# A change to a kernel

A Trainium2 kernel in raw Bass. Each change is traced through the code before it is run; then its result is given, and at the end why.

## The inputs

From the reference program:

~~~python
kernel_name = 'mk_hybrid_d1_jaxref_r8_48e9aa'
~~~

The reference program's inputs, by name, type and shape:

~~~text
L0_attn_a_x: float32 [1, 2048, 128]
L0_attn_a_w_qkv: float32 [128, 384]
L0_attn_a_w_out: float32 [128, 128]
L0_attn_a_b_out: float32 [128]
L0_attn_b_Wq: float32 [128, 128]
L0_attn_b_bq: float32 [128]
L0_attn_b_Wk: float32 [128, 128]
L0_attn_b_bk: float32 [128]
L0_attn_b_Wv: float32 [128, 128]
L0_attn_b_bv: float32 [128]
L0_attn_b_Wo: float32 [128, 128]
L0_attn_b_bo: float32 [128]
L0_attn_b_projection: float32 [16, 32, 8]
L0_ffn_Wqkv: float32 [6, 128, 3072]
L0_ffn_q_scale: float32 [6, 64]
L0_ffn_k_scale: float32 [6, 64]
L0_ffn_Wo: float32 [6, 1024, 128]
L0_ffn_ln_g: float32 [6, 128]
L0_ffn_ln_b: float32 [6, 128]
L0_ffn_W1: float32 [6, 128, 682]
L0_ffn_b1: float32 [6, 682]
L0_ffn_W2: float32 [6, 341, 128]
L0_ffn_b2: float32 [6, 128]
~~~

## The kernel

This version passes the check below. Parts that the changes do not touch are left out, as marked.

~~~python
from contextlib import ExitStack, contextmanager
import numpy as np
import concourse.bass as bass
from concourse import mybir
F32 = mybir.dt.float32
BF16 = mybir.dt.bfloat16
ALU = mybir.AluOpType
ACT = mybir.ActivationFunctionType
AX = mybir.AxisListType
P = 128
D = 128
N = 2048
NT = N // P
DEPTH = 6
HEADS = 16
DH = 64
INNER = HEADS * DH
WINDOW = 32
BLK = 32
NB = P // BLK
KEYS = BLK + WINDOW
PAIRS = HEADS // 2
# ... lines 23 to 30 left out
AD = D // HEADS
HQ = 4
# ... lines 33 to 35 left out
def host_tables():
    f = np.float32
    half = np.arange(0, DH, 2, dtype=f)
    inv_freq = (f(1.0) / np.power(f(10000.0), half / f(DH))).astype(f)
# ... lines 40 to 42 left out
    base = ((half + f(0.4 * DH)) / f(1.4 * DH)).astype(f)
# ... lines 44 to 48 left out
    sign = np.where(np.arange(DH) < DH // 2, f(-1), f(1))
    qk_scale = f(8.0)
    rope = np.stack([cos * scale * qk_scale, sign * sin * scale * qk_scale, cos * inv, sign * sin * inv])
    rope = rope.astype(f).reshape(4, NT, P, DH).transpose(2, 0, 1, 3)
    q = np.arange(P) % BLK
    c = np.arange(KEYS)
# ... lines 55 to 57 left out
    start = np.where(np.arange(P)[:, None] % DH < BLK, first, rest)
# ... lines 59 to 88 left out
def softmax_attention(nc, tag, x_in, w_qkv, w_out, b_out, consts, x_out, xf, xa):
    with ExitStack() as ctx:
        sems = []
        def sb(name, shape, dt=F32):
            return ctx.enter_context(nc.sbuf_tensor(f"{tag}_{name}", shape, dt))
        def sem(name):
            sems.append(ctx.enter_context(nc.semaphore(f"{tag}_{name}")))
            return sems[-1]
        ps_s = [ctx.enter_context(nc.psum_tensor(f"{tag}_scores{i}", [P, 512], F32)) for i in range(3)]
        ps_max = [ctx.enter_context(nc.psum_tensor(f"{tag}_max{i}", [P, 512], F32)) for i in range(3)]
        ps_o = ctx.enter_context(nc.psum_tensor(f"{tag}_sums", [P, 512], F32))
# ... lines 100 to 102 left out
        wqkv = sb("wqkv", [P, 3 * D])
# ... lines 104 to 135 left out
        pe_xT, act_xT, pe_qkv, act_qk, act_v = sem("pe_xT"), sem("act_xT"), sem("pe_qkv"), sem("act_qk"), sem("act_v")
# ... lines 137 to 143 left out
        pe_aT, act_aT, pe_y, pl_xb, dv_y = sem("pe_aT"), sem("act_aT"), sem("pe_y"), sem("pl_xb"), sem("dv_y")
        own = {e: sem(f"own_{e}") for e in ("pool",)}
        PASS, STEPS = 4 * NT, 2 * NT
# ... lines 147 to 160 left out
        def of(g):
            return slice(g * GT, g * GT + GT)
# ... lines 163 to 172 left out
        def _(sp):
# ... lines 174 to 176 left out
            sp.dma_start(wqkv[:], w_qkv).then_inc(ld_c, 16)
# ... lines 178 to 190 left out
        def _(pool):
# ... lines 192 to 232 left out
            def head(h, u):
                if exists(h, 1) and u != 0:
                    pool.wait_ge(pe_pv, NT * h + 2).then_inc(own["pool"], 1)
                    put_v(h + 1, (u + 1) % 2)
                if exists(h, 2):
                    pool.wait_ge(pe_second, 2 * h + 2).then_inc(own["pool"], 1)
# ... lines 239 to 253 left out
        def _(act):
            act.sem_inc(act_ex, AHEAD)
            def put_xT(g):
                act.wait_ge(pe_xT, g + 1)
                if g >= 2:
                    act.wait_ge(pe_qkv, g - 1)
                act.copy(xnT[:, g % 2, :, :], ps_t[:].rearrange("p (s q) -> p s q", s=GT)).then_inc(act_xT, 1)
            put_xT(0)
            for g in range(NG):
                if g + 1 < NG:
                    put_xT(g + 1)
                act.wait_ge(pe_qkv, g + 1)
# ... lines 266 to 282 left out
            def head(h, u):
                for n in range(STEPS):
# ... lines 285 to 300 left out
            for g in range(NG):
# ... lines 302 to 304 left out
                act.copy(aoT[:, g % 2, :, :], ps_t[:].rearrange("p (s q) -> p s q", s=GT)).then_inc(act_aT, 1)
        @block.vector
        def _(dve):
# ... lines 308 to 355 left out
            def negate(h, p):
# ... lines 357 to 359 left out
                for i in range(3):
                    dve.wait_ge(dv_neg, 3 * h + (i + 1))
                    at = stack[:, p, 0, :, 72 + i]
                    dve.tensor_copy(at, neg[:, i, :]).then_inc(dv_negp, 1)
                    if i < 2:
                        dve.wait_ge(dv_negp, 3 * h + (i + 1))
                        dve.tensor_tensor(neg[:, i + 1, :], neg[:, i, :], at, ALU.subtract).then_inc(dv_neg, 1)
            def sums(h):
                dve.wait_ge(pe_pv, NT * h + (NT + 2))
                dve.tensor_copy(osum[:], ps_o[:]).then_inc(dv_os, 1)
            def outputs(h):
# ... lines 371 to 375 left out
                at = ao[:, :, h * AD:h * AD + AD] if isinstance(h, int) else ao[:, :, bass.ds(h * AD, AD)]
                dve.tensor_tensor(at.rearrange("p (g s) d -> p g s d", g=NG), both[:, :, :, 0:AD],
                                  by_tile.unsqueeze(3).broadcast_to([P, NG, GT, AD]), ALU.mult).then_inc(dv_ao, 1)
            def head(h, u):
                for n in range(STEPS):
# ... lines 381 to 409 left out
        def _(pe):
            pe.sem_inc(pe_pv, 2)
            def transpose_x(g):
                pe.wait_ge(dv_xn, g + 1)
                if g:
                    pe.wait_ge(act_xT, g)
# ... lines 416 to 420 left out
            for g in range(NG):
                if g + 1 < NG:
                    transpose_x(g + 1)
                pe.wait_ge(act_xT, g + 1)
                if g:
                    pe.wait_ge(act_v, g)
                for s in range(GT):
                    last = pe.matmul(quarter[s][:, 0:3 * D], xnT[:, g % 2, s, :], wqkv[:], start=True, stop=True)
                last.then_inc(pe_qkv, 1)
# ... lines 430 to 461 left out
            def values(h, p, kt):
# ... lines 463 to 465 left out
                for g in range(NG):
                    last = pe.matmul(ps_o[VW * g:VW * g + VW, :], v_head[:, p, kt, :], pex[:, kt % 2, g, :],
                                     start=(kt == 0), stop=(kt == NT - 1), tile_position=(0, VW * g))
# ... lines 469 to 476 left out
            def head(h, u):
                pe.wait_ge(act_second, 2 * h + 2)
                pe.wait_ge(pl_vh, h + 1)
                for n in range(STEPS):
# ... lines 481 to 516 left out
            for g in range(NG + 1):
                if g < NG:
                    if g:
                        pe.wait_ge(act_aT, g)
# ... lines 521 to 523 left out
                if g >= 1:
                    pe.wait_ge(act_aT, g)
# ... lines 526 to 528 left out
def local_stack(nc, tag, w, consts, xf, xa):
    with ExitStack() as ctx:
        sems, per_layer, ahead = [], {}, {}
        def sb(name, shape, dt=F32):
            return ctx.enter_context(nc.sbuf_tensor(f"{tag}_{name}", shape, dt))
        def sem(name, each=0, start=0):
            s = ctx.enter_context(nc.semaphore(f"{tag}_{name}"))
            sems.append(s)
            per_layer[s.num], ahead[s.num] = each, start
            return s
        def upto(s, L, n, by=1):
            return L * per_layer[s.num] + (n * by + (by + ahead[s.num]))
        def bank(i, n=1):
            return ctx.enter_context(nc.psum_tensor(f"{tag}_bank{i}", [P, n, 512], F32))
# ... lines 543 to 546 left out
        ps_qk = banks[0:2]
# ... lines 548 to 550 left out
        ps_o = ps_po[:, :, 2 * P:3 * P]
# ... lines 552 to 555 left out
        wqkv = sb("wqkv", [P, 3 * INNER])
# ... lines 557 to 563 left out
        qk_scales = sb("qk_scales", [P, 2, DH])
        rope0 = sb("rope0", [P, 4, NT, DH])
        rope = sb("rope", [P, 4, NT, DH])
        mask = sb("mask", [P, 2, 2 * KEYS])
        mask_bf = sb("mask_bf", [P, 2, 2 * KEYS], BF16)
# ... lines 569 to 572 left out
        xT = sb("xT", [P, 2, P])
        sq = sb("sq", [P, 2, 512])
        ss = sb("ss", [P, 2, 8])
        rn = sb("rn", [P, 2, 8])
        qh = sb("qh", [P, 2, 512])
        t1 = sb("t1", [P, 2, 512])
        t2 = sb("t2", [P, 2, 512])
        qr = sb("qr", [P, 2, 512])
        qT = sb("qT", [P, PAIRS, P])
        kT = sb("kT", [P, PAIRS, WINDOW + P])
        vt = sb("vt", [P, 2, INNER])
        vw = sb("vw", [P, 2, NB, PAIRS // 2 * P])
        nmx = sb("nmx", [P, 2, 4])
        ex = sb("ex", [P, 2, 4, KEYS])
        sm = sb("sm", [P, 2, 4])
        rd = sb("rd", [P, 2, 4])
        pn = sb("pn", [P, 2, 4, KEYS])
        pT = sb("pT", [P, 2, 2, P])
        aT = sb("aT", [P, 2, PAIRS, P])
        xr = sb("xr", [P, 2, D])
        fx = sb("fx", [P, 2, FT, D])
        fxs = sb("fxs", [P, 2, FT, D])
        fy = sb("fy", [P, 2, FT, D])
        st6 = sb("st6", [P, 2, FT, 6])
        mv = sb("mv", [P, 2, FT, 2])
        var = sb("var", [P, 2, FT])
        rstd = sb("rstd", [P, 2, FT])
        xn = sb("xn", [P, 2, FT, D])
        xnT = sb("xnT", [P, 2, FQ])
        gl = sb("gl", [P, 2, 3, FQ])
        ag = sb("ag", [P, 2, 3, FQ])
        STEPS = 4 * NT
        ld_ident, ld_rope, ld_mask, zeroed, act_const = (sem("ld_ident"), sem("ld_rope"), sem("ld_mask"), sem("zeroed"),
                                                          sem("act_const"))
        ld_wqkv, ld_scales, ld_wo, ld_wf = sem("ld_wqkv", 16), sem("ld_scales", 32), sem("ld_wo", 16), sem("ld_wf", 13 * 16)
        ld_x = [sem(f"ld_x{p}", 32 * NT // 2) for p in range(2)]
        ld_r = [sem(f"ld_r{p}", 16 * NT // 2) for p in range(2)]
        ld_vw = [sem(f"ld_vw{p}", 160 * NT // 2, 160) for p in range(2)]
        ld_f = [sem(f"ld_f{p}", 16 * NF // 2) for p in range(2)]
        ld_fs = [sem(f"ld_fs{p}", 32 * NF // 2) for p in range(2)]
        st_a, st_f = sem("st_a", 16 * NT, 32), sem("st_f", 16 * NF, 16 * NF)
        pe_xT, act_xT, pe_Wo, dv_y = sem("pe_xT", NT, 2), sem("act_xT", NT), sem("pe_Wo", NT, 2), sem("dv_y", NT, 4)
        pe_v, act_v = sem("pe_v", 2 * NT, 3), sem("act_v", 2 * NT, 1)
        pe_qkv, act_sq, dv_ssq = sem("pe_qkv", STEPS), sem("act_sq", STEPS), sem("dv_ssq", STEPS, 2)
        pl_rn, dv_qh, dv_t2, pl_qr = (sem("pl_rn", STEPS, 2), sem("dv_qh", STEPS, 2),
                                             sem("dv_t2", STEPS), sem("pl_qr", STEPS, 2))
# ... lines 619 to 625 stand in the diff
        pl_b2, pe_fT, act_fT, pe_out, dv_fy = (sem("pl_b2", NF), sem("pe_fT", NF, 2), sem("act_fT", NF, 1), sem("pe_out", NF, 2),
                                               sem("dv_fy", NF, 2))
        pe_h, act_gelu, dv_ag = sem("pe_h", 3 * NF, 6), sem("act_gelu", 3 * NF), sem("dv_ag", 3 * NF, 6)
        own = {e: sem(f"own_{e}") for e in ("pe", "dve", "pool", "sp")}
        def real(t, c, lag):
            return not isinstance(t, int) or 0 <= 4 * t + c - lag < STEPS
        def layer(eng, body, group, L, last):
            for t in range(3):
                body(L, t, t % 2)
            with eng.Fori(0, (NT - 6) // 2) as i:
                for q in range(2):
                    body(L, 2 * i + (3 + q), (3 + q) % 2)
            for t in range(NT - 3, NT):
                body(L, t, t % 2)
            for t in range(NT, NT + 3):
                if t < last:
                    body(L, t, t % 2)
                if t < NT + 2:
                    group(L, t - NT, t % 2)
            groups(eng, group, L)
        def groups(eng, body, L):
            for m in range(2, NF + 3):
                body(L, m, m % 2)
        def row(t):
            return slice(t, t + 1) if isinstance(t, int) else bass.ds(t, 1)
        def rows(dram, first, n):
            return dram[bass.ds(first, n), :]
        KIND = [0, 1, 0, 1]
        HALF = [0, 0, 1, 1]
        block = ctx.enter_context(clearing(nc, sems))
        def load_xs(eng, L, t, p):
            eng.wait_ge(st_f, upto(st_f, L - 1, t >> 1, 16))
            eng.dma_start(xs[:, p, 0:64], rows(xf, t * P + 1, P)[:, 0:64]).then_inc(ld_x[p], 16)
            eng.dma_start(xs[:, p, 64:128], rows(xf, t * P, P)[:, 64:128]).then_inc(ld_x[p], 16)
        @block.sync
        def _(sp):
            for s in (st_a, st_f, ld_vw[0], ld_vw[1]):
                sp.sem_inc(s, ahead[s.num])
            def load_wqkv(layer):
                sp.dma_start(wqkv[:], w["Wqkv"][bass.ds(layer, 1), :, :].rearrange("l d n -> (l d) n")).then_inc(ld_wqkv, 16)
            def load_scales(layer):
                for n, name in enumerate(("q_scale", "k_scale")):
                    sp.dma_start(qk_scales[:, n, :], w[name][bass.ds(layer, 1), :].broadcast_to([P, DH])).then_inc(ld_scales, 16)
            def load_wo(layer):
# ... lines 670 to 680 left out
            def tile(L, t, q):
                known = isinstance(t, int)
                if not known or 0 <= t - 1 < NT:
                    sp.wait_ge(act_v, upto(act_v, L, 2 * t - 1)).then_inc(own["sp"], 1)
                    sp.wait_ge(pe_o, upto(pe_o, L, 4 * t - 9))
                    p = 1 - q
                    for jj in range(2):
                        k, cols = KEYS * jj, slice(512 * jj, 512 * jj + 512)
                        sp.dma_start(vw[k:k + WINDOW, p, 0, :], vt[P - WINDOW:P, 1 - p, cols]).then_inc(ld_vw[p], 16)
                        sp.dma_start(vw[k + WINDOW:k + KEYS, p, 0, :], vt[0:BLK, p, cols]).then_inc(ld_vw[p], 16)
                        for blk in range(1, NB):
                            r = BLK * blk - WINDOW
                            sp.dma_start(vw[k:k + KEYS, p, blk, :], vt[r:r + KEYS, p, cols]).then_inc(ld_vw[p], 16)
                if not known or t + 2 < NT:
                    sp.wait_ge(pe_xT, upto(pe_xT, L, t)).then_inc(own["sp"], 1)
                    load_xs(sp, L, t + 2, q)
                if known and t == NT:
                    sp.wait_ge(pe_qkv, upto(pe_qkv, L, STEPS - 1)).then_inc(own["sp"], 1)
                    sp.wait_ge(pl_rope, upto(pl_rope, L, 5)).then_inc(own["sp"], 1)
# ... lines 700 to 703 left out
                if not known or 0 <= t - 3 < NT:
                    sp.wait_ge(dv_y, upto(dv_y, L, t - 3)).then_inc(own["sp"], 1)
                    sp.wait_ge(st_a, upto(st_a, L, t - 4, 16)).then_inc(own["sp"], 1)
                    sp.dma_start(rows(xa, (t - 3) * P + 1, P), xr[:, 1 - q, :]).then_inc(st_a, 16)
                if not known or 0 <= t - 2 < NT:
                    sp.wait_ge(st_a, upto(st_a, L, t - 4, 16)).then_inc(own["sp"], 1)
                    sp.dma_start(xr[:, q, :], rows(xf, (t - 2) * P + 1, P)).then_inc(ld_r[q], 16)
            def load_shifted(L, m, q):
                sp.wait_ge(dv_xn, upto(dv_xn, L, m - 2)).then_inc(own["sp"], 1)
                sp.wait_ge(st_a, upto(st_a, L, 2 * m + 1, 16)).then_inc(own["sp"], 1)
# ... lines 714 to 716 left out
            def group(L, m, q):
                known = isinstance(m, int)
                if not known or m + 2 < NF:
                    load_shifted(L, m + 2, q)
                if not known or 0 <= m - 1 < NF:
                    sp.wait_ge(dv_fy, upto(dv_fy, L, m - 3)).then_inc(own["sp"], 1)
                    sp.dma_start(fx[:, 1 - q, :, :],
                                 rows(xa, (m - 1) * FQ + 1, FQ).rearrange("(s p) d -> p s d", p=P)).then_inc(ld_f[1 - q], 16)
                if not known or m >= 3:
                    sp.wait_ge(dv_fy, upto(dv_fy, L, m - 3)).then_inc(own["sp"], 1)
# ... lines 727 to 729 left out
                if known and m == 2:
                    sp.wait_ge(pe_Wo, upto(pe_Wo, L, NT - 1)).then_inc(own["sp"], 1)
                    load_wo((L + 1) % DEPTH)
                if known and m == NF - 2:
                    for p in range(2):
                        sp.wait_ge(pe_xT, upto(pe_xT, L, NT - 2 + p)).then_inc(own["sp"], 1)
                        load_xs(sp, L + 1, p, p)
                if known and m == NF + 1:
                    sp.wait_ge(pe_out, upto(pe_out, L, NF - 1)).then_inc(own["sp"], 1)
                    sp.wait_ge(pl_b2, upto(pl_b2, L, NF - 1)).then_inc(own["sp"], 1)
# ... lines 740 to 760 left out
        def _(pool):
# ... lines 762 to 765 left out
            def fold_rope(n, kind):
                pool.wait_ge(ld_scales, upto(ld_scales, n, 0, 32))
                whole = qk_scales[:, kind, :].unsqueeze(1).broadcast_to([P, NT, DH])
                halves = qk_scales[:, kind, :].rearrange("p (a b) -> p a b", a=2)[:, ::-1, :]
                pool.tensor_tensor(rope[:, 2 * kind, :, :], rope0[:, 2 * kind, :, :], whole, ALU.mult).then_inc(pl_rope, 1)
                for a in range(2):
                    sl = slice(a * 32, a * 32 + 32)
# ... lines 773 to 775 left out
            def tile(L, t, q):
                for c in range(4):
                    n, b = 4 * t + c, c % 2
                    if real(t, c, 0):
                        pool.wait_ge(dv_ssq, upto(dv_ssq, L, n)).then_inc(own["pool"], 1)
                        pool.wait_ge(dv_qh, upto(dv_qh, L, n - 2))
                        pool.tensor_tensor(rn[:, b, :], ss[:, b, :], minus_half[:], ALU.pow).then_inc(pl_rn, 1)
                    if real(t, c, 1):
                        pool.wait_ge(dv_t2, upto(dv_t2, L, n - 1))
                        pool.wait_ge(pe_qkT, upto(pe_qkT, L, n - 3))
                        pool.tensor_tensor(qr[:, 1 - b, :], t1[:, 1 - b, :], t2[:, 1 - b, :], ALU.add).then_inc(pl_qr, 1)
            def inverse_std(L, m, q):
                pool.wait_ge(dv_mv, upto(dv_mv, L, m)).then_inc(own["pool"], 1)
                pool.tensor_scalar(var[:, q, :], mv[:, q, :, 1], 1e-5, None, ALU.add).then_inc(pl_var, 1)
                pool.wait_ge(pl_var, upto(pl_var, L, m))
                pool.tensor_tensor(rstd[:, q, :], var[:, q, :], minus_half[:, 0:FT], ALU.pow).then_inc(pl_rstd, 1)
            def group(L, m, q):
                known = isinstance(m, int)
                if known and m == 0:
                    inverse_std(L, 0, 0)
                if not known or m + 1 < NF:
                    inverse_std(L, m + 1, 1 - q)
                if not known or 0 <= m - 2 < NF:
                    pool.wait_ge(ld_wf, upto(ld_wf, L, 0, 13 * 16))
                    pool.wait_ge(ld_f[q], upto(ld_f[q], L, (m - 2) >> 1, 16))
                    pool.tensor_tensor(fx[:, q, :, :], fx[:, q, :, :], b2[:].unsqueeze(1).broadcast_to([P, FT, D]),
                                       ALU.add).then_inc(pl_b2, 1)
                if known and m < 2:
                    pool.wait_ge(dv_t2, upto(dv_t2, L, STEPS - 1))
                    fold_rope(L + 1, m)
            pool.wait_ge(zeroed, 5)
            pool.wait_ge(ld_rope, 16)
            fold_rope(0, 0)
            fold_rope(0, 1)
            with pool.Fori(0, DEPTH) as L:
                layer(pool, tile, group, L, NT + 1)
        @block.scalar
        def _(act):
            for s in (act_v, act_exp, act_qk, act_pT, act_aT, act_fT):
                act.sem_inc(s, ahead[s.num])
            def put_mask():
                act.wait_ge(ld_mask, 16)
                act.copy(mask_bf[:], mask[:]).then_inc(act_const, 1)
            def put_xT(L, t, p):
                act.wait_ge(pe_xT, upto(pe_xT, L, t))
                act.wait_ge(pe_v, upto(pe_v, L, 2 * t - 3))
                act.copy(xT[:, p, :], ps_v[:, 0:P]).then_inc(act_xT, 1)
# ... lines 823 to 836 stand in the diff
                        act.wait_ge(ld_vw[1 - q], upto(ld_vw[1 - q], L, (t - 1) >> 1, 160))
                        by_pair = vt[:, q, :].rearrange("p (jj g c) -> p g jj c", jj=2, g=4)
                        act.copy(by_pair[:, 2 * half:2 * half + 2, :, :],
                                 ps_v[:].rearrange("p (g jj c) -> p g jj c", g=2, jj=2)).then_inc(act_v, 1)
                    if c == 1 and real(t + 1, 0, 0):
                        put_xT(L, t + 1, 1 - q)
                    if real(t, c, 7):
                        tj, g = t + (c - 7) // 4, (c - 7) % 4
                        p = (q + (c - 7) // 4) % 2
                        act.wait_ge(pe_o, upto(pe_o, L, n - 7))
                        act.wait_ge(pe_Wo, upto(pe_Wo, L, tj - 2))
                        act.copy(aT[:, p, 2 * g:2 * g + 2, :], ps_o).then_inc(act_aT, 1)
                    if real(t, c, 4):
                        act.wait_ge(dv_max, upto(dv_max, L, n - 4))
                        act.wait_ge(dv_pn, upto(dv_pn, L, n - 6))
                        for u in range(4):
                            h, jj = u // 2, u % 2
                            last = act.activation(ex[:, b, u, :], ps_s[:, h, KEYS * jj:KEYS * jj + KEYS], ACT.Exp,
                                                  bias=nmx[:, b, u:u + 1], accum_out=sm[:, b, u:u + 1])
                        last.then_inc(act_exp, 1)
                    if real(t, c, 2):
                        tj, cj = t + (c - 2) // 4, (c - 2) % 4
                        pairs = slice(4 * HALF[cj], 4 * HALF[cj] + 4)
                        act.wait_ge(pe_qkT, upto(pe_qkT, L, n - 2))
                        act.wait_ge(pe_s, upto(pe_s, L, 4 * tj - 3 + 2 * HALF[cj]))
                        if KIND[cj] == 0:
                            act.copy(qT[:, pairs, :], ps_qkT[:].rearrange("p (j q) -> p j q", j=4)).then_inc(act_qk, 1)
                        else:
                            act.copy(kT[:, pairs, 0:WINDOW], kT[:, pairs, P:P + WINDOW]).then_inc(act_kprev, 1)
                            act.wait_ge(act_kprev, upto(act_kprev, L, 2 * tj + HALF[cj]))
                            act.copy(kT[:, pairs, WINDOW:], ps_qkT[:].rearrange("p (j q) -> p j q", j=4)).then_inc(act_qk, 1)
            def group(L, m, q):
                known = isinstance(m, int)
                if known and m == 0:
                    act.wait_ge(ld_wf, upto(ld_wf, L, 0, 13 * 16))
                if not known or m < NF:
                    act.wait_ge(pe_fT, upto(pe_fT, L, m))
                    act.wait_ge(pe_h, upto(pe_h, L, 3 * m - 4))
                    act.activation(xnT[:, q, :], ps_fT[:, 0:FQ], ACT.Identity, bias=ln_b[:], scale=ln_g[:]).then_inc(act_fT, 1)
                if not known or 0 <= m - 1 < NF:
                    for c, (_, f) in enumerate(HCH):
                        act.wait_ge(pe_h, upto(pe_h, L, 3 * m - 3 + c))
                        act.wait_ge(dv_ag, upto(dv_ag, L, 3 * m - 9 + c))
                        act.activation(gl[0:f, 1 - q, c, :], ps_h[1 - q][c][0:f, 0:FQ], ACT.Gelu,
                                       bias=b1[0:f, 3 + c:4 + c]).then_inc(act_gelu, 1)
            act.wait_ge(ld_ident, 16)
            for r in (slice(0, DH), slice(DH, P)):
                act.copy(twice_bf[r, :].rearrange("p (b q) -> p b q", b=2),
                         ident[r, r].unsqueeze(1).broadcast_to([DH, 2, DH])).then_inc(act_const, 1)
# ... lines 886 to 892 left out
        def _(dve):
            for s in (dv_ssq, dv_qh, dv_y, dv_pn, dv_kzero, dv_xn, dv_fy, dv_ag):
# ... lines 895 to 897 left out
            def tile(L, t, q):
                for c in range(4):
                    n, b = 4 * t + c, c % 2
                    if c == 0 and real(t - 3, 0, 0):
# ... lines 902 to 904 left out
                    if real(t, c, 1):
                        dve.wait_ge(pl_rn, upto(pl_rn, L, n - 1))
                        dve.scalar_tensor_tensor(out=heads(qh[:, 1 - b, :]), in0=rn[:, 1 - b, :].unsqueeze(2).broadcast_to([P, 8, DH]),
                                                 scalar=1e12, in1=heads(ps_qk[1 - b][:]), op0=ALU.min, op1=ALU.mult).then_inc(dv_qh, 1)
                    if real(t, c, 0):
                        dve.wait_ge(act_sq, upto(act_sq, L, n))
                        dve.wait_ge(pl_rn, upto(pl_rn, L, n - 2))
                        dve.tensor_reduce(ss[:, b, :], heads(sq[:, b, :]), AX.X, ALU.add).then_inc(dv_ssq, 1)
                    if real(t, c, 4):
                        dve.wait_ge(pe_s, upto(pe_s, L, n - 4))
                        dve.wait_ge(act_exp, upto(act_exp, L, n - 6))
                        dve.tensor_reduce(nmx[:, b, :].rearrange("p (h j) -> p h j", h=2),
                                          ps_s[:, :, 0:2 * KEYS].rearrange("p h (j c) -> p h j c", j=2), AX.X, ALU.max,
                                          negate=True).then_inc(dv_max, 1)
                    if real(t, c, 5):
# ... lines 920 to 923 left out
                        dve.tensor_tensor(pn[:, 1 - b, :, :], ex[:, 1 - b, :, :],
                                          rd[:, 1 - b, :].unsqueeze(2).broadcast_to([P, 4, KEYS]), ALU.mult).then_inc(dv_pn, 1)
                    if real(t, c, 1):
                        tj, cj = t + (c - 1) // 4, (c - 1) % 4
                        dve.wait_ge(dv_qh, upto(dv_qh, L, n - 1))
                        dve.wait_ge(pl_qr, upto(pl_qr, L, n - 3))
                        dve.tensor_tensor(heads(t1[:, 1 - b, :]), heads(qh[:, 1 - b, :]),
                                          rope[:, 2 * KIND[cj], row(tj), :].broadcast_to([P, 8, DH]), ALU.mult)
                        dve.tensor_tensor(split(t2[:, 1 - b, :]), split(qh[:, 1 - b, :])[:, :, ::-1, :],
                                          rope[:, 2 * KIND[cj] + 1, row(tj), :].broadcast_to([P, 8, DH]).rearrange(
                                              "p h (a b) -> p h a b", a=2), ALU.mult).then_inc(dv_t2, 1)
            def row_stats(L, m, q):
# ... lines 936 to 939 left out
                dve.wait_ge(dv_st, upto(dv_st, L, m)).then_inc(own["dve"], 1)
                for s in range(FT):
                    last = dve.bn_aggr(mv[:, q, s, :], st6[:, q, s, :])
                last.then_inc(dv_mv, 1)
            def group(L, m, q):
                known = isinstance(m, int)
                if known and m == 0:
                    row_stats(L, 0, 0)
                if not known or m < NF:
                    dve.wait_ge(pl_rstd, upto(pl_rstd, L, m))
                    dve.wait_ge(pe_fT, upto(pe_fT, L, m - 2))
                    for s in range(FT):
                        last = dve.tensor_scalar(xn[:, q, s, :], fxs[:, q, s, :], mv[:, q, s, 0:1], rstd[:, q, s:s + 1],
                                                 ALU.subtract, ALU.mult)
                    last.then_inc(dv_xn, 1)
                if not known or m >= 3:
                    dve.wait_ge(pe_out, upto(pe_out, L, m - 3))
                    dve.wait_ge(pl_b2, upto(pl_b2, L, m - 3))
                    dve.wait_ge(st_f, upto(st_f, L, m - 5, 16))
                    dve.tensor_tensor(fy[:, 1 - q, :, :], ps_f[:, 0:FQ].rearrange("p (s d) -> p s d", s=FT), fx[:, 1 - q, :, :],
                                      ALU.add).then_inc(dv_fy, 1)
                if not known or m + 1 < NF:
                    row_stats(L, m + 1, 1 - q)
                if not known or 0 <= m - 1 < NF:
                    dve.wait_ge(ld_wf, upto(ld_wf, L, 0, 13 * 16))
                    for c, (_, f) in enumerate(HCH):
                        dve.wait_ge(act_gelu, upto(act_gelu, L, 3 * m - 3 + c))
                        dve.wait_ge(pe_out, upto(pe_out, L, m - 3))
                        dve.scalar_tensor_tensor(out=ag[0:f, 1 - q, c, :], in0=ps_h[1 - q][c][0:f, FQ:2 * FQ], scalar=b1[0:f, c:c + 1],
                                                 in1=gl[0:f, 1 - q, c, :], op0=ALU.add, op1=ALU.mult).then_inc(dv_ag, 1)
            for buf in (vt, vw, pT):
                dve.memset(buf[:], 0.0).then_inc(zeroed, 1)
            with dve.Fori(0, DEPTH) as L:
                dve.wait_ge(pl_rope, upto(pl_rope, L, 5)).then_inc(own["dve"], 1)
                layer(dve, tile, group, L, NT + 3)
                dve.wait_ge(pe_s, upto(pe_s, L, STEPS - 1))
                dve.memset(kT[:, :, P:P + WINDOW], 0.0).then_inc(dv_kzero, 1)
        @block.tensor
        def _(pe):
            for s in (pe_xT, pe_Wo, pe_v, pe_qkT, pe_s, pe_pT, pe_o, pe_fT, pe_out, pe_h):
                pe.sem_inc(s, ahead[s.num])
            def transpose_x(L, t, p):
                pe.wait_ge(ld_x[p], upto(ld_x[p], L, t >> 1, 32))
                pe.wait_ge(act_v, upto(act_v, L, 2 * t - 2))
                pe.transpose(ps_v[:, 0:P], xs[:, p, :], ident[:]).then_inc(pe_xT, 1)
            def tile(L, t, q):
# ... lines 986 to 991 stand in the diff
                        pe.wait_ge(dv_pn, upto(dv_pn, L, n - 6))
                        pe.wait_ge(act_aT, upto(act_aT, L, n - 8))
                        for h in range(2):
# ... lines 995 to 1005 stand in the diff
                        half = c // 2
                        pe.wait_ge(act_v, upto(act_v, L, 2 * t + half - 1))
                        if not half:
                            pe.wait_ge(dv_y, upto(dv_y, L, t - 3))
                        if half and real(t + 1, 0, 0):
# ... lines 1011 to 1034 stand in the diff
                        if first and c == 0:
                            pe.wait_ge(act_const, 3)
                        pe.wait_ge(act_qk, upto(act_qk, L, 4 * t - (3 if g < 2 else 1)))
                        pe.wait_ge(act_exp, upto(act_exp, L, n - 5)).then_inc(own["pe"], 1)
                        for h in range(2):
                            r = slice(DH * h, DH * h + DH)
                            for o in (slice(0, DH), slice(DH, P)):
                                seen = 0 if first and o.start == 0 else 1
                                pe.matmul(ps_s[o, h, 0:2 * KEYS], twice_bf[r, o], mask_bf[r, seen, :], start=True, stop=False,
                                          tile_position=(DH * h, o.start))
                        for jj in range(2):
                            j = 2 * g + jj
                            for blk in range(NB):
                                o, keys = slice(BLK * blk, BLK * blk + BLK), slice(BLK * blk, BLK * blk + KEYS)
                                for h in range(2):
                                    r = slice(DH * h, DH * h + DH)
# ... lines 1051 to 1056 stand in the diff
                        pe.wait_ge(dv_y, upto(dv_y, L, t - 3))
                        for j in range(PAIRS):
                            last = pe.matmul(ps_y[:, 0:P], aT[:, q, j, :], wo[:, j, :], start=(j == 0), stop=(j == PAIRS - 1))
                        last.then_inc(pe_Wo, 1)
                    if real(t, c, 2):
                        pe.wait_ge(pl_qr, upto(pl_qr, L, n - 2))
                        pe.wait_ge(act_qk, upto(act_qk, L, n - 3))
                        for j in range(4):
                            last = pe.transpose(ps_qkT[:, P * j:P * j + P], qr[:, b, P * j:P * j + P], ident[:])
                        last.then_inc(pe_qkT, 1)
            def group(L, m, q):
                known = isinstance(m, int)
                if known and m == 0:
                    pe.wait_ge(dv_qh, upto(dv_qh, L, STEPS - 1))
                    pe.wait_ge(ld_wf, upto(ld_wf, L, 0, 13 * 16))
                if known and m == 1:
                    pe.wait_ge(act_exp, upto(act_exp, L, STEPS - 1))
                    pe.wait_ge(act_qk, upto(act_qk, L, STEPS - 1))
                if not known or m < NF:
                    pe.wait_ge(dv_xn, upto(dv_xn, L, m))
                    pe.wait_ge(act_fT, upto(act_fT, L, m - 1))
                    for s in range(FT):
                        last = pe.transpose(ps_fT[:, P * s:P * s + P], xn[:, q, s, :], ident[:])
                    last.then_inc(pe_fT, 1)
                if not known or 0 <= m - 1 < NF:
                    pe.wait_ge(act_fT, upto(act_fT, L, m - 1))
                    for c, (f0, f) in enumerate(HCH):
                        pe.wait_ge(dv_ag, upto(dv_ag, L, 3 * m - 9 + c))
                        pe.matmul(ps_h[1 - q][c][0:f, 0:FQ], w1[:, HID + f0:HID + f0 + f], xnT[:, 1 - q, :], start=True, stop=True)
                        pe.matmul(ps_h[1 - q][c][0:f, FQ:2 * FQ], w1[:, f0:f0 + f], xnT[:, 1 - q, :], start=True,
                                  stop=True).then_inc(pe_h, 1)
                if not known or 0 <= m - 2 < NF:
                    pe.wait_ge(dv_ag, upto(dv_ag, L, 3 * m - 4))
                    pe.wait_ge(dv_fy, upto(dv_fy, L, m - 3))
                    for s in range(FT):
                        for c, (_, f) in enumerate(HCH):
                            last = pe.matmul(ps_f[:, P * s:P * s + P], ag[0:f, q, c, P * s:P * s + P], w2[0:f, c, :],
                                             start=(c == 0), stop=(c == 2))
                    last.then_inc(pe_out, 1)
                if known and m == 1:
                    pe.wait_ge(dv_y, upto(dv_y, L, NT - 1)).then_inc(own["pe"], 1)
            pe.wait_ge(ld_ident, 16)
            with pe.Fori(0, DEPTH) as L:
                transpose_x(L, 0, 0)
                pe.wait_ge(ld_wqkv, upto(ld_wqkv, L, 0, 16))
                pe.wait_ge(ld_wo, upto(ld_wo, L, 0, 16)).then_inc(own["pe"], 1)
                layer(pe, tile, group, L, NT + 2)
def linear_attention(nc, tag, x_in, w, consts, x_out, xf):
    with ExitStack() as ctx:
        sems = []
        def sb(name, shape, dt=F32):
            return ctx.enter_context(nc.sbuf_tensor(f"{tag}_{name}", shape, dt))
        def sem(name):
            sems.append(ctx.enter_context(nc.semaphore(f"{tag}_{name}")))
            return sems[-1]
        banks = [ctx.enter_context(nc.psum_tensor(f"{tag}_bank{i}", [P, 512], F32)) for i in range(8)]
        ps_t = banks[4]
        ps_qk = banks[5:7]
        ps_kv = banks[7]
        GQ = GT * P
        HG = HEADS // HQ
        C = HQ * AD
        ps_y = banks[5:7]
        wqkv = sb("wqkv", [P, 3, D])
# ... lines 1121 to 1137 left out
        sq = sb("sq", [P, GT, 2, D])
# ... lines 1139 to 1160 left out
        pe_xT, act_xT, pe_qkv, dv_qk, dv_v = sem("pe_xT"), sem("act_xT"), sem("pe_qkv"), sem("dv_qk"), sem("dv_v")
        act_sq, dv_ss, act_root, dv_newton, dv_rn, dv_qkn = (sem("act_sq"), sem("dv_ss"), sem("act_root"), sem("dv_newton"),
# ... lines 1163 to 1166 left out
        pe_o, dv_nrm, dv_rec, dv_ao, pe_aT, act_aT, pe_y, dv_y = (sem("pe_o"), sem("dv_nrm"), sem("dv_rec"), sem("dv_ao"),
                                                                  sem("pe_aT"), sem("act_aT"), sem("pe_y"), sem("dv_y"))
# ... lines 1169 to 1172 left out
        def of(g):
            return slice(g * GT, g * GT + GT)
        @block.sync
        def _(sp):
            for g in range(NG):
                sp.dma_start(x2[:, of(g), :], grouped(x_in, g * GQ)).then_inc(ld_x[g], 16)
                sp.dma_start(y[:, of(g), :], grouped(xf, g * GQ + 1)).then_inc(ld_x[g], 16)
                if g == 0:
                    sp.dma_start(ident[:], consts["ident"]).then_inc(ld_c, 16)
                    for i, n in enumerate("qkv"):
                        sp.dma_start(wqkv[:, i, :], w["W" + n]).then_inc(ld_c, 16)
# ... lines 1184 to 1214 left out
        def _(act):
# ... lines 1216 to 1222 left out
            for g in range(NG + 1):
# ... lines 1224 to 1226 left out
                if g < NG:
                    act.wait_ge(pe_xT, g + 1)
                    act.copy(xnT[:], ps_t[:].rearrange("p (s q) -> p s q", s=GT)).then_inc(act_xT, 1)
                if g >= 1:
                    act.wait_ge(pe_qkT, g)
                    for i in (1, 0):
                        last = act.copy(qkT[:, i, :], ps_qk[i][:])
                    last.then_inc(act_qkT, 1)
                if g < NG:
                    act.wait_ge(dv_qk, g + 1)
                    act.activation(sq[:], qk[:], ACT.Square).then_inc(act_sq, 1)
            for g in range(NG):
# ... lines 1239 to 1241 left out
                act.copy(aoT[:, g % 2, :, :], ps_t[:].rearrange("p (s q) -> p s q", s=GT)).then_inc(act_aT, 1)
        @block.vector
        def _(dve):
# ... lines 1245 to 1258 left out
            def unit_length(g):
                dve.wait_ge(act_sq, g + 1)
                dve.tensor_reduce(ss[:], by_head(sq[:]), AX.X, ALU.add).then_inc(dv_ss, 1)
# ... lines 1262 to 1288 left out
            for g in range(NG + 1):
# ... lines 1290 to 1296 left out
                if g < NG:
                    normalise(g, g)
                    dve.wait_ge(ld_c, LC)
                    dve.wait_ge(pe_qkv, g + 1)
# ... lines 1301 to 1317 left out
            def quotients(g):
                def sums(s):
                    at = (s % 2) * HG * (C + HQ)
                    return banks[2 * (g % 2) + s // 2][:, at:at + HG * (C + HQ)].rearrange("p (g c) -> p g c", g=HG)
                dve.wait_ge(pe_o, g + 1)
# ... lines 1323 to 1349 left out
        def _(pe):
# ... lines 1351 to 1356 left out
            for g in range(NG + 1):
# ... lines 1358 to 1362 left out
                if g >= 1:
                    pe.wait_ge(dv_qkn, g)
                    for i in (1, 0):
                        for s in range(GT):
                            last = pe.transpose(ps_qk[i][:, P * s:P * s + P], qkn[:, s, i, :], ident[:])
                    last.then_inc(pe_qkT, 1)
                if g < NG:
                    pe.wait_ge(act_xT, g + 1)
                    if g >= 2:
                        pe.wait_ge(dv_qp, HG * (g - 1))
                    for s in range(GT):
                        last = pe.matmul(banks[s][:, 0:3 * D], xnT[:, s, :], wqkv[:].rearrange("p k d -> p (k d)"), start=True, stop=True)
                    last.then_inc(pe_qkv, 1)
# ... lines 1376 to 1390 left out
            def weighted(g):
                if g >= 2:
                    pe.wait_ge(dv_ao, g - 1)
                for s in range(GT):
                    for i in range(HG):
                        at = ((s % 2) * HG + i) * (C + HQ)
                        last = pe.matmul(banks[2 * (g % 2) + s // 2][:, at:at + C + HQ],
                                         qp[:, i, P * (g * GT + s):P * (g * GT + s) + P], kvd[:, i, :], start=True, stop=True)
                last.then_inc(pe_o, 1)
            weighted(0)
            for g in range(NG):
# ... lines 1402 to 1404 left out
                if g:
                    pe.wait_ge(act_aT, g)
# ... lines 1407 to 1409 left out
                pe.wait_ge(act_aT, g + 1)
# ... lines 1411 to 1415 left out
def add_stack(nc, tag, x_in, xf, out):
    with ExitStack() as ctx:
# ... lines 1418 to 1435 left out
        def _(dve):
            for g in range(NG):
                s = slice(g * GT, g * GT + GT)
# ... lines 1439 to 1470 left out
~~~

## The check

Each version is built for the chip and then run in the instruction-level simulator with its race detector on. The run must end, and the outputs must be finite and agree with the reference within bounds. A version can fail by a data race, a semaphore race, a deadlock, NaN or inf, wrong values, a read of memory that it has not written, or a refusal by the build. The simulator fills memory that was never written with NaN and refuses most reads of bytes that still belong to an earlier tile. The race detector takes semaphore waits and drains, with what follows from them, as order. Queue order serves between TensorE's matmuls and transposes, except in the row-tile case below; on another engine it does not order a compute instruction's write after an earlier compute instruction's read, whatever the distance. It also counts as data races, when nothing orders them, two engines on one PSUM bank and 32-partition quadrant, reads included; two matmuls from different row tiles of one tiling mode into one bank and quadrant; and two Pool instructions in which different Q7 cores both read or both write the same 16 partitions, the cores being counted from each operand's start partition. A wait on an engine's compute instruction covers its earlier compute instructions. Most reads of SBUF or PSUM bytes last written under another tensor's name are refused, padding included.

## Change 1, to the kernel above

~~~diff
--- before.py
+++ after.py
@@ -619,7 +619,7 @@
         pe_qkT, act_kprev, act_qk = sem("pe_qkT", STEPS, 2), sem("act_kprev", STEPS // 2), sem("act_qk", STEPS, 1)
         pe_s, dv_max, act_exp = sem("pe_s", STEPS, 4), sem("dv_max", STEPS), sem("act_exp", STEPS, 2)
         dv_rd, dv_pn, pe_pT, act_pT = sem("dv_rd", STEPS), sem("dv_pn", STEPS, 2), sem("pe_pT", STEPS, 2), sem("act_pT", STEPS, 1)
-        pe_o, act_aT = sem("pe_o", STEPS, 8), sem("act_aT", STEPS, 1)
+        pe_o, act_aT = sem("pe_o", STEPS, 8), sem("act_aT", STEPS, 2)
         dv_kzero, pl_rope = sem("dv_kzero", 1, 1), sem("pl_rope", 6)
         dv_st, dv_mv, pl_var, pl_rstd, dv_xn = (sem("dv_st", NF), sem("dv_mv", NF), sem("pl_var", NF), sem("pl_rstd", NF),
                                                 sem("dv_xn", NF, 2))
@@ -823,14 +823,14 @@
             def tile(L, t, q):
                 for c in range(4):
                     n, b = 4 * t + c, c % 2
+                    if real(t, c, 0):
+                        act.wait_ge(pe_qkv, upto(pe_qkv, L, n))
+                        act.wait_ge(dv_ssq, upto(dv_ssq, L, n - 2))
+                        act.activation(sq[:, b, :], ps_qk[b][:], ACT.Square).then_inc(act_sq, 1)
                     if real(t, c, 6):
                         act.wait_ge(pe_pT, upto(pe_pT, L, n - 6))
                         act.wait_ge(pe_o, upto(pe_o, L, n - 8))
                         act.copy(pT[:, b, :, :], ps_pT.rearrange("p (h q) -> p h q", h=2)).then_inc(act_pT, 1)
-                    if real(t, c, 0):
-                        act.wait_ge(pe_qkv, upto(pe_qkv, L, n))
-                        act.wait_ge(dv_ssq, upto(dv_ssq, L, n - 2))
-                        act.activation(sq[:, b, :], ps_qk[b][:], ACT.Square).then_inc(act_sq, 1)
                     if c % 2 == 0 and real(t, c, 0):
                         half = c // 2
                         act.wait_ge(pe_v, upto(pe_v, L, 2 * t + half))
@@ -986,6 +986,11 @@
                 known = isinstance(t, int)
                 for c in range(4):
                     n, b = 4 * t + c, c % 2
+                    if real(t, c, 0):
+                        pe.wait_ge(act_xT, upto(act_xT, L, t))
+                        pe.wait_ge(dv_qh, upto(dv_qh, L, n - 2))
+                        at = INNER * KIND[c] + 512 * HALF[c]
+                        pe.matmul(ps_qk[b][:], xT[:, q, :], wqkv[:, at:at + 512], start=True, stop=True).then_inc(pe_qkv, 1)
                     if real(t, c, 6):
                         if known and n == 6:
                             pe.wait_ge(dv_fy, upto(dv_fy, L - 1, NF - 1))
@@ -995,11 +1000,6 @@
                             last = pe.transpose(ps_pT[:, P * h:P * h + P],
                                                 pn[:, b, 2 * h:2 * h + 2, :].rearrange("p u c -> p (u c)"), ident[:])
                         last.then_inc(pe_pT, 1)
-                    if real(t, c, 0):
-                        pe.wait_ge(act_xT, upto(act_xT, L, t))
-                        pe.wait_ge(dv_qh, upto(dv_qh, L, n - 2))
-                        at = INNER * KIND[c] + 512 * HALF[c]
-                        pe.matmul(ps_qk[b][:], xT[:, q, :], wqkv[:, at:at + 512], start=True, stop=True).then_inc(pe_qkv, 1)
                     if c == 1 and real(t + 1, 0, 0):
                         transpose_x(L, t + 1, 1 - q)
                     if c % 2 == 0 and real(t, c, 0):
@@ -1011,24 +1011,6 @@
                             pe.wait_ge(act_xT, upto(act_xT, L, t + 1))
                         at = 2 * INNER + 512 * half
                         pe.matmul(ps_v[:], xT[:, q, :], wqkv[:, at:at + 512], start=True, stop=True).then_inc(pe_v, 1)
-                    if real(t, c, 7):
-                        tj, g = t + (c - 7) // 4, (c - 7) % 4
-                        p = (q + (c - 7) // 4) % 2
-                        if g == 0:
-                            pe.wait_ge(ld_vw[p], upto(ld_vw[p], L, tj >> 1, 160))
-                        pe.wait_ge(act_aT, upto(act_aT, L, n - 8))
-                        turned = min(n - 6, STEPS - 1) if known else n - 6
-                        pe.wait_ge(act_pT, upto(act_pT, L, turned)).then_inc(own["pe"], 1)
-                        for blk in range(NB):
-                            qs = slice(BLK * blk, BLK * blk + BLK)
-                            for jj in range(2):
-                                k = slice(KEYS * jj, KEYS * jj + KEYS)
-                                for h in range(2):
-                                    r = slice(DH * h, DH * h + DH)
-                                    at = P * g + DH * h
-                                    last = pe.matmul(ps_o[r, jj, qs], vw[k, p, blk, at:at + DH], pT[k, 1 - b, h, qs],
-                                                     start=True, stop=True, tile_position=(KEYS * jj, DH * h))
-                        last.then_inc(pe_o, 1)
                     if real(t, c, 4):
                         g = c
                         first = known and t == 1
@@ -1051,6 +1033,24 @@
                                     last = pe.matmul(ps_s[o, h, KEYS * jj:KEYS * jj + KEYS], qT[r, j, o], kT[r, j, keys],
                                                      start=False, stop=(jj == 1), tile_position=(DH * h, BLK * blk))
                         last.then_inc(pe_s, 1)
+                    if real(t, c, 7):
+                        tj, g = t + (c - 7) // 4, (c - 7) % 4
+                        p = (q + (c - 7) // 4) % 2
+                        if g == 0:
+                            pe.wait_ge(ld_vw[p], upto(ld_vw[p], L, tj >> 1, 160))
+                        pe.wait_ge(act_aT, upto(act_aT, L, n - 8))
+                        turned = min(n - 6, STEPS - 1) if known else n - 6
+                        pe.wait_ge(act_pT, upto(act_pT, L, turned)).then_inc(own["pe"], 1)
+                        for blk in range(NB):
+                            qs = slice(BLK * blk, BLK * blk + BLK)
+                            for jj in range(2):
+                                k = slice(KEYS * jj, KEYS * jj + KEYS)
+                                for h in range(2):
+                                    r = slice(DH * h, DH * h + DH)
+                                    at = P * g + DH * h
+                                    last = pe.matmul(ps_o[r, jj, qs], vw[k, p, blk, at:at + DH], pT[k, 1 - b, h, qs],
+                                                     start=True, stop=True, tile_position=(KEYS * jj, DH * h))
+                        last.then_inc(pe_o, 1)
                     if c == 3 and real(t - 2, 0, 0):
                         pe.wait_ge(act_aT, upto(act_aT, L, 4 * t - 5))
                         pe.wait_ge(act_v, upto(act_v, L, min(2 * t, 2 * NT - 2) + 1 if known else 2 * t + 1))
~~~

### Trace

1. Hunks in order.
 - Semaphore table: `act_aT` gets `ahead` 2 instead of 1, with 64 per layer unchanged.
 - ACT `tile`: the Square block (lag 0: `ps_qk[b]`, `sq`, `act_sq`) moves ahead of the lag-6 copy (`ps_pT` to `pT`, `act_pT`).
 - PE `tile`: the q/k matmul (lag 0, `ps_qk[b]`, `pe_qkv`) moves ahead of the lag-6 transposes (`ps_pT`, `pe_pT`).
 - PE `tile`: the lag-7 block (`ps_o`, `pe_o`) moves behind the lag-4 scores (`ps_s`, `pe_s`), before `ps_y`.

2. `act_aT` count. `upto` gives 64L + n + 1 + ahead, and ACT runs `act.sem_inc(s, ahead[s.num])` with act_aT in its list. Both sides therefore shift by one.
 - L=0, n=6: the lag-6 wait asks for step -2, value 1, and 2 is present.
 - n=7: lag-7 asks for step -1, value 2, present.
 - n=8: lag-7 asks for step 0, value 3, which only the first aT copy gives.
 - L=1, n=6: 65 against 66 after layer 0.
 
 No wait loosens. All increments are ACT's, and all the printed waits are PE's.

3. Does the q/k matmul lose protection by running before lag-6? Its own waits are `act_xT` t and `dv_qh` n-2. The qh write of n-2 follows `pl_rn` n-2, then `dv_ssq` n-2, then `act_sq` n-2, so both readers of `ps_qk[b]` are finished. At n=6 the `dv_fy` wait of layer L-1 now comes after the matmul, but n=0..5 already used both ps_qk banks without it. Nothing there depended on lag-6.

4. Bank of `ps_pT` and `ps_o`. `ps_o = ps_po[:, :, 2 * P:3 * P]`; the definition of `ps_pT` is left out, so a shared bank is assumed. The cycle at n=20:
 - Transposes for step 14 wait `act_aT` 12, ACT's read of the previous `ps_o`.
 - ACT copies pT 14 after `pe_pT` 14.
 - Lag-7 for step 13 waits `act_aT` 12 and `act_pT` 14, so the ps_pT read is over before ps_o is written.
 - ACT copies aT 13 after `pe_o` 13; the transposes at n=21 wait `act_aT` 13.
 
 The scores in between touch only `ps_s`. The alternation is intact.

5. Scores earlier: did they borrow lag-7's `act_pT` wait? Overwriting `ps_s` at n needs exp n-5 and max n-5. `pe.wait_ge(act_exp, upto(act_exp, L, n - 5))` gives the first, and that exp waited `dv_max` n-5. qT and kT come through `act_qk`: t=5, c=0 waits step 17, c=2 waits step 19. The mask has `act_const`. Every operand has its own wait.

6. What did `pe_s` or `pe_qkv` formerly imply that is lost? `pe_s` no longer covers lag-7 of the same trip, so readers of pT, vw and ps_o matter. ACT's pT write waits `pe_o` n-8 itself; SP's vw load waits `pe_o` 4t-9; the aT copy waits `pe_o` n-7. The pn overwrite for step n-5 needs transposes n-7; its lines 920-923 are left out, but DVE waited `pe_s` n-4 just before, and lag-6 still precedes the scores. At n=68 no scores remain, but `pe_s` 63 from n=67 covers transposes 61, the ones needed. Likewise `act_sq` no longer covers the pT copy of its trip, but PE waits `act_pT` directly.

7. Can the new orders cycle? Trip n on PE: the q/k matmul needs qh n-2 from DVE trip n-1, whose [1] block needs rn from Pool trip n-2. Lag-6 needs pn n-6, from DVE trip n-1, which needs `pe_s` n-5 from PE trip n-1 and exp n-6 from ACT trip n-2. Scores need exp n-5, ACT trip n-1, whose aT copy waits `pe_o` n-8, PE trip n-1. Lag-7 needs pT n-6 in ACT trip n; before it ACT does Square n, fed by PE's first block of that trip. ACT then waits `pe_v` (before lag-7 on PE), next `pe_o` n-7, next max n-4, for which scores are already issued. Every edge points to an earlier trip or an earlier block.

8. First and last trips. At n=4..5 only q/k, x, v and scores run; n=6 adds transposes; n=7 gives lag-7 with turned 1. At t=16, n=64..67, PE runs lag-6, lag-4, lag-7; n=68, 69 run lag-6 and lag-7; n=70 has turned = min(64, 63) = 63 and step 63. Wo at t=17 waits `act_aT` 63, so the ps_o read precedes PE's group 2 onwards.

9. TensorE row tiles: with lag-7 behind the scores, jj picks both row tile and bank of `ps_o`, and h picks row tile and bank of `ps_s`. Different row tiles still never write one bank together; the Trainium skill's PSUM page makes that the hazard. The following `ps_y` block waits `act_aT`, `act_v` and `dv_y` on its own.

10. Weighing: no fault found. The riskiest access is the delayed `ps_o` write beside the ps_pT read, closed by `pe.wait_ge(act_pT, upto(act_pT, L, turned))`. The forecast is a pass; left-out bank assignments are the remaining doubt.

Verdict before the run: it passes the check (chance of passing: 91 in 100).

### Result

The version failed with a data race.

~~~text
PsumBankConflict: PSUM bank conflict (core 0): PE WRITE(f_bank4) and the earlier Activation READ(f_bank4) both use PSUM bank 4, partitions 0-31, and nothing orders them: the earlier instruction is Activation instruction #1192 and engine PE is only synchronized with Activation instructions through #1191.
Prior Instruction I-10315 : ACT TensorCopy wait:S[f_pe_o]>=R[Activation_tmp_10308] out=[dt.float32@f_pT_set:[[512, 128], [1, 256]]] in=[dt.float32@f_bank4_set:[[1024, 128], [1, 256]]]  update:S[f_act_pT]++1
Current Instruction I-12761 :  PE Matmult wait:S[f_act_aT]>=R[PE_tmp_12592] out=[dt.float32@f_bank4_set:[[1024, 128], [1, 128]]] in=[dt.float32@f_ident_set:[[128, 128], [1, 128]], dt.float32@f_pn_set+256:[[512, 128], [1, 128]]] start_tensor_calc=True stop_tensor_calc=True is_transpose=True tile_size=(128, 128) tile_position=(0, 0) 
~~~

## Trying a fix

The message sets PE's transpose into `f_bank4` (it carries the `act_aT` wait) against ACT's `ps_pT` to `pT` copy, #1192; PE has reached only #1191. From trip 8 on, lag-7 of the previous trip has waited `act_pT` n-7. Trip 6 has no lag-7, so at n=7 nothing direct covers copy 0: the transposes wait `act_aT` -1, already present, and `dv_pn` 1. Formerly copy 0 preceded Square 6 on ACT; DVE's trip 6 waits `act_sq` 6 before writing pn 1, so `dv_pn` 1 covered the copy. Moving Square ahead leaves #1191, the Square, covered, and #1192 not. Step 4 checked only the steady state. The repair must supply copy 0's completion before transposes 1; a PE wait does so and keeps Square early.

~~~diff
--- before.py
+++ after.py
@@ -995,4 +995,6 @@
                         if known and n == 6:
                             pe.wait_ge(dv_fy, upto(dv_fy, L - 1, NF - 1))
+                        if known and n == 7:
+                            pe.wait_ge(act_pT, upto(act_pT, L, 0))
                         pe.wait_ge(dv_pn, upto(dv_pn, L, n - 6))
                         pe.wait_ge(act_aT, upto(act_aT, L, n - 8))
~~~

At n=7 PE waits for 64L + 2 on `act_pT`: the 1 given ahead, earlier layers' 64 each, and copy 0. That copy follows `pe_pT` 0 from trip 6 and needs no later PE work, so no cycle appears. Trip 7 is always unrolled, and later trips keep their lag-7 waits. The remaining risk is another order that `act_sq` or `pe_s` used to carry into left-out lines; the printed users have waits of their own. Chance of passing: 88 in 100.

The patched version passed the check.

The pass confirms that an `act_pT` wait for copy 0 at n=7 closes the reported conflict; the patched version was not run on a chip. It cures the fault and keeps every move of the change. The wait adds no order that the kernel before the change lacked, since `dv_pn` 1 then implied that copy. Putting ACT's copy back before Square is another place to mend, not run.

## Why change 1 failed

The rule comes from the message and the Trainium skill's PSUM page, which agree: two engines on one bank and quadrant need ordering. Before the change that order was indirect, from ACT through DVE to PE. A chip would be exposed too: overlap raises `PSUM_COLLISION`, or the transposes overwrite transposed softmax weights that ACT has not copied.

The trace in hindsight. Step 4 went wrong: "The cycle at n=20" was run only in the middle, where `act_aT` 12 does cover the pT 13 copy. Step 2 had already computed step -1 with value 2 "present" at n=7, so that wait orders nothing there, yet step 8 passed n=7 with only "lag-7 with turned 1". Step 8 also left the `ps_qkT` transposes out of n=4..5, a slip that does not bear on the race.

Step 6 found the lost cover and dismissed it: "Likewise `act_sq` no longer covers the pT copy of its trip, but PE waits `act_pT` directly". That wait stands in the lag-7 block, behind the transposes of the same trip, so it can guard only the transposes of the next trip, and trip 6 has no lag-7 block to guard those of n=7. Step 10 rested on the same wait, which does close the `ps_o` write that it names, but not the transposes at n=7. The patched version adds one ahead of the transposes at n=7.

The conclusion in step 2 about the shifted `act_aT` count holds.

To carry over. When a change swaps two instructions on one engine, list the waits that covered the formerly earlier one through the semaphore of the formerly later one, and run the first trips where a lagged wait is already met by its initial value. A direct wait counts only if it stands before the access it is meant to guard.
